# Raw-Bass kernel for two layers of k-nearest-neighbour graph blocks: on-chip neighbour search, mask transposition and eight projection-and-mix steps

A Trainium2 kernel in raw Bass, reviewed for correctness before it was run.

## The reference

~~~python
import numpy as np
import jax
import jax.numpy as jnp
def _softmax(x, axis=-1):
    return jax.nn.softmax(x, axis=axis)
def _gelu(x):
    return jax.nn.gelu(x, approximate=True)
def _silu(x):
    return jax.nn.silu(x)
def _sigmoid(x):
    return jax.nn.sigmoid(x)
def _layernorm(x, axis=-1, eps=1e-05):
    m = jnp.mean(x, axis=axis, keepdims=True)
    v = jnp.var(x, axis=axis, keepdims=True)
    return (x - m) / jnp.sqrt(v + eps)
def _scatter_add(tgt, idx, src, axis=0):
    return tgt.at[idx].add(src)
def _segment_sum(src, seg, n):
    return jax.ops.segment_sum(src, seg, n)
kernel_name = 'mk_xattn_seq_d2_seqx_r8_f1928b'
def setup_inputs(seed: int=0):
    np.random.seed(seed)
    _w = jnp.asarray
    def _rec_inputs():
        import jax
        import jax.numpy as jnp
        _rk = jax.random.key(seed)
        x = 0.0002279 + 0.9999 * jax.random.normal(jax.random.fold_in(_rk, 1), (2, 256, 512), jnp.float32)
        _lenS = 256 - jax.random.randint(jax.random.fold_in(_rk, 7), (2,), 0, max(1, 256 // 4) + 1, jnp.int32)
        _lenS2 = 512 - jax.random.randint(jax.random.fold_in(_rk, 8), (2,), 0, max(1, 512 // 4) + 1, jnp.int32)
        _ctx_4096P = jax.random.normal(jax.random.fold_in(_rk, 11), (2, 16, 512), jnp.float32)
        _ctx_4096c = jax.random.dirichlet(jax.random.fold_in(_rk, 511), 0.3 * jnp.ones((16,), jnp.float32), (2, 512))
        _ctx_4096t = jnp.einsum('bsk,bkd->bsd', _ctx_4096c, _ctx_4096P)
        _ctx_4096t = _ctx_4096t * jax.lax.rsqrt(jnp.mean(jnp.square(_ctx_4096t)) + 1e-12) * 0.953939
        ctx_4096 = -0.000702761 + 1.00443 * (_ctx_4096t + 0.3 * jax.random.normal(jax.random.fold_in(_rk, 611), (2, 512, 512), jnp.float32))
        fside_BxSxS_0 = -0.000132966 + 0.0502041 * jax.random.normal(jax.random.fold_in(_rk, 12), (2, 256, 256), jnp.float32)
        return (x, ctx_4096, fside_BxSxS_0)
    x, ctx_4096, fside_BxSxS_0 = _rec_inputs()
    def _L0_xattn_setup():
        import jax, jax.numpy as jnp
        import numpy as np
        K = 8
        NUM_BLOCKS = 4
        SLOPE = 0.01
        def _lrelu(x):
            return jnp.where(x >= 0, x, SLOPE * x)
        def _knn_indices(xyz, k):
            sq = jnp.sum(xyz * xyz, axis=1)
            d2 = sq[:, :, None] + sq[:, None, :] - 2.0 * jnp.einsum('bdn,bdm->bnm', xyz, xyz)
            _, idx = jax.lax.top_k(-d2, k)
            return idx
        def _group_point(p, idx_t):
            return jnp.take_along_axis(p[:, :, None, :], idx_t, axis=3)
        key = jax.random.key(seed)
        k1, k2, k3, k4 = jax.random.split(key, 4)
        b, n, d = (4, 512, 64)
        xyz = jax.random.normal(k1, (b, 3, n), dtype=jnp.float32)
        points = jax.random.normal(k2, (b, d, n), dtype=jnp.float32)
        w_center = jax.random.normal(k3, (NUM_BLOCKS, d, d), dtype=jnp.float32) * 0.05
        w_neighbor = jax.random.normal(k4, (NUM_BLOCKS, d, d), dtype=jnp.float32) * 0.05
        return {'xyz': xyz, 'points': points, 'w_center': w_center, 'w_neighbor': w_neighbor}
    _L0_xattn_all = _L0_xattn_setup()
    _L0_xattn_in = {k: v for k, v in _L0_xattn_all.items() if k in ()}
    del _L0_xattn_all
    def _L1_xattn_setup():
        import jax, jax.numpy as jnp
        import numpy as np
        K = 8
        NUM_BLOCKS = 4
        SLOPE = 0.01
        def _lrelu(x):
            return jnp.where(x >= 0, x, SLOPE * x)
        def _knn_indices(xyz, k):
            sq = jnp.sum(xyz * xyz, axis=1)
            d2 = sq[:, :, None] + sq[:, None, :] - 2.0 * jnp.einsum('bdn,bdm->bnm', xyz, xyz)
            _, idx = jax.lax.top_k(-d2, k)
            return idx
        def _group_point(p, idx_t):
            return jnp.take_along_axis(p[:, :, None, :], idx_t, axis=3)
        key = jax.random.key(seed)
        k1, k2, k3, k4 = jax.random.split(key, 4)
        b, n, d = (4, 512, 64)
        xyz = jax.random.normal(k1, (b, 3, n), dtype=jnp.float32)
        points = jax.random.normal(k2, (b, d, n), dtype=jnp.float32)
        w_center = jax.random.normal(k3, (NUM_BLOCKS, d, d), dtype=jnp.float32) * 0.05
        w_neighbor = jax.random.normal(k4, (NUM_BLOCKS, d, d), dtype=jnp.float32) * 0.05
        return {'xyz': xyz, 'points': points, 'w_center': w_center, 'w_neighbor': w_neighbor}
    _L1_xattn_all = _L1_xattn_setup()
    _L1_xattn_in = {k: v for k, v in _L1_xattn_all.items() if k in ()}
    del _L1_xattn_all
    return {'x': x, 'ctx_4096': ctx_4096, 'fside_BxSxS_0': fside_BxSxS_0}
def reference(x, ctx_4096, fside_BxSxS_0):
    import jax
    import jax.numpy as jnp
    def _L0_xattn_ref(xyz, points, w_center, w_neighbor):
        import jax, jax.numpy as jnp
        import numpy as np
        K = 8
        NUM_BLOCKS = 4
        SLOPE = 0.01
        def _lrelu(x):
            return jnp.where(x >= 0, x, SLOPE * x)
        def _knn_indices(xyz, k):
            sq = jnp.sum(xyz * xyz, axis=1)
            d2 = sq[:, :, None] + sq[:, None, :] - 2.0 * jnp.einsum('bdn,bdm->bnm', xyz, xyz)
            _, idx = jax.lax.top_k(-d2, k)
            return idx
        def _group_point(p, idx_t):
            return jnp.take_along_axis(p[:, :, None, :], idx_t, axis=3)
        idx = _knn_indices(xyz, K)
        idx_t = jnp.transpose(idx, (0, 2, 1))[:, None, :, :]
        for i in range(NUM_BLOCKS):
            shortcut = points
            p = _lrelu(points)
            g = _group_point(p, idx_t)
            c = jnp.einsum('oi,bin->bon', w_center[i], p)
            gn = jnp.einsum('oi,bikn->bokn', w_neighbor[i], g)
            points = (c + gn.sum(axis=2)) / (K + 1.0) + shortcut
        return points
    def _L1_xattn_ref(xyz, points, w_center, w_neighbor):
        import jax, jax.numpy as jnp
        import numpy as np
        K = 8
        NUM_BLOCKS = 4
        SLOPE = 0.01
        def _lrelu(x):
            return jnp.where(x >= 0, x, SLOPE * x)
        def _knn_indices(xyz, k):
            sq = jnp.sum(xyz * xyz, axis=1)
            d2 = sq[:, :, None] + sq[:, None, :] - 2.0 * jnp.einsum('bdn,bdm->bnm', xyz, xyz)
            _, idx = jax.lax.top_k(-d2, k)
            return idx
        def _group_point(p, idx_t):
            return jnp.take_along_axis(p[:, :, None, :], idx_t, axis=3)
        idx = _knn_indices(xyz, K)
        idx_t = jnp.transpose(idx, (0, 2, 1))[:, None, :, :]
        for i in range(NUM_BLOCKS):
            shortcut = points
            p = _lrelu(points)
            g = _group_point(p, idx_t)
            c = jnp.einsum('oi,bin->bon', w_center[i], p)
            gn = jnp.einsum('oi,bikn->bokn', w_neighbor[i], g)
            points = (c + gn.sum(axis=2)) / (K + 1.0) + shortcut
        return points
    x = _L0_xattn_ref(ctx_4096, x, fside_BxSxS_0, fside_BxSxS_0)
    x = _L1_xattn_ref(ctx_4096, x, fside_BxSxS_0, fside_BxSxS_0)
    return x
_drawn_inputs = setup_inputs
def setup_inputs(seed=0):
    import zlib
    import numpy as np
    out = dict(_drawn_inputs(seed))
    spreads = {}
    factors = {}
    for name, (base, spread) in spreads.items():
        noise = np.random.default_rng([zlib.crc32(name.encode()), seed]).standard_normal(out[name].shape)
        drawn = base * np.exp(spread * noise) if base else spread * noise
        out[name] = jnp.asarray(drawn.astype(out[name].dtype))
    for name, factor in factors.items():
        out[name] = (out[name] * factor).astype(out[name].dtype)
    return out
~~~

## The kernel

A first version; none has passed the check yet.

The kernel computes pairwise distances once per batch, keeping only the upper block triangle from the tensor engine and filling the lower one with transposes. It finds the eight nearest columns with `max` and `match_replace`, and turns the mask plus identity into a matrix `near`. Each of the eight steps is then a projection by the weight followed by a product with `near`, with the projection split into two float32r parts to keep fp32 accuracy. Eight PSUM banks are shared between phases, and hand-placed semaphores let the two batches overlap.

~~~python
from contextlib import ExitStack
import concourse.bass as bass
from concourse import mybir
P = 128
NEIGHBOURS = 8
NUM_BLOCKS = 4
LAYERS = 2
SLOPE = 0.01
TAKEN = -(2.0 ** 127)
ALU = mybir.AluOpType
ACT = mybir.ActivationFunctionType
F32 = mybir.dt.float32
F32R = mybir.dt.float32r
BF16 = mybir.dt.bfloat16
def graph_blocks_kernel(nc: bass.Bass, x: bass.AP, xyz: bass.AP, w: bass.AP, out: bass.AP):
    B, C, N = x.shape
    D = xyz.shape[1]
    W_COUNT = w.shape[0]
    DT, CT, NT = D // P, C // P, N // P
    STEPS = LAYERS * NUM_BLOCKS
    HALF = NT // 2
    assert B == 2 and W_COUNT == 2 and NT == 4 and CT == 2 and N == 512 and C * HALF == 512
    with ExitStack() as ctx:
        def sb(name, shape, dt):
            return ctx.enter_context(nc.sbuf_tensor(name, shape, dt))
        def sem(name):
            return ctx.enter_context(nc.semaphore(name))
        def sems(name, n):
            return [sem(f"{name}{i}") for i in range(n)]
        xyz_sb = [sb(f"xyz_sb{b}", [P, DT, N], F32) for b in range(B)]
        squares = [sb(f"squares{b}", [P, DT, N], F32) for b in range(B)]
        square_sum = [sb(f"square_sum{b}", [P, DT - 1, N], F32) for b in range(B)]
        norm_col = sb("norm_col", [P, B, NT], F32)
        norm_pair = [sb(f"norm_pair{b}", [P, NT, N], F32) for b in range(B)]
        keys = [sb(f"keys{b}", [P, NT, N], F32) for b in range(B)]
        top8 = sb("top8", [P, B, NT, NEIGHBOURS], F32)
        marked = sb("marked", [P, B, NT, N], BF16)
        mask = [sb(f"mask{b}", [P, NT, N], BF16) for b in range(B)]
        near = [sb(f"near{b}", [P, NT, N], F32R) for b in range(B)]
        w_sb = sb("w_sb", [P, W_COUNT, CT, C], F32)
        wT = sb("wT", [P, W_COUNT, CT, C], F32)
        points = [sb(f"points{b}", [P, CT, N], F32) for b in range(B)]
        p = [sb(f"p{b}", [P, CT, N], F32) for b in range(B)]
        proj_hi = [sb(f"proj_hi{b}", [P, NT, C], F32R) for b in range(B)]
        proj_lo = [sb(f"proj_lo{b}", [P, NT, C], F32R) for b in range(B)]
        ident = sb("ident", [P, P], F32)
        ident_bf = sb("ident_bf", [P, P], BF16)
        ones = sb("ones", [P, P], F32)
        bank = [ctx.enter_context(nc.psum_tensor(f"bank{i}", [P, 512], F32)) for i in range(8)]
        mix_ps = [[bank[0], bank[1]], [bank[2], bank[3]]]
        proj_ps = [[bank[4], bank[5]], [bank[6], bank[7]]]
        gram_ps = [[bank[0], bank[1], bank[2], bank[3]], [bank[4], bank[5], bank[0], bank[1]]]
        norm_row_ps = bank[6]
        norm_col_ps = bank[7]
        keyT_ps = [None, bank[2][:, 0:P], bank[2][:, P:3 * P], bank[3][:, 0:3 * P]]
        wT_ps = [bank[4], bank[5]]
        maskT_ps = [bank[2], bank[3]]
        xyz_loaded = [sems(f"xyz_loaded{b}_", DT) for b in range(B)]
        w_loaded = sem("w_loaded")
        x_loaded = sems("x_loaded", B)
        out_stored = sem("out_stored")
        consts_ready = sem("consts_ready")
        squared = sems("squared", B)
        summed = sems("summed", B)
        norm_col_done = sem("norm_col_done")
        norm_col_copied = sem("norm_col_copied")
        norm_row_done = sem("norm_row_done")
        norm_pair_ready = sems("norm_pair_ready", B)
        gram_done = sems("gram_done", B)
        keys_made = sems("keys_made", B)
        keyT_done = sems("keyT_done", B)
        keyT_copied = sems("keyT_copied", B)
        top8_found = sem("top8_found")
        top8_marked = sem("top8_marked")
        mask_ready = sems("mask_ready", B)
        maskT_done = sems("maskT_done", B)
        near_ready = sems("near_ready", B)
        wT_done = sem("wT_done")
        wT_copied = sem("wT_copied")
        p_ready = sems("p_ready", B)
        projected = sems("projected", B)
        hi_ready = sems("hi_ready", B)
        lo_ready = sems("lo_ready", B)
        mixed = sems("mixed", B)
        updated = sems("updated", B)
        block = ctx.enter_context(nc.Block())
        def rows(r):
            return slice(r * P, (r + 1) * P)
        @block.sync
        def _(sp):
            xyz_tiles = xyz.rearrange("b (t q) n -> b t q n", q=P)
            for t in range(DT):
                sp.dma_start(xyz_sb[0][:, t, :], xyz_tiles[0, t]).then_inc(xyz_loaded[0][t], 16)
            sp.dma_start(points[0][:, :, :], x[0].rearrange("(t q) n -> q t n", q=P)).then_inc(x_loaded[0], 16)
            for t in range(DT):
                sp.dma_start(xyz_sb[1][:, t, :], xyz_tiles[1, t]).then_inc(xyz_loaded[1][t], 16)
            sp.dma_start(points[1][:, :, :], x[1].rearrange("(t q) n -> q t n", q=P)).then_inc(x_loaded[1], 16)
            for s in range(W_COUNT):
                sp.dma_start(w_sb[:, s, :, :], w[s].rearrange("(t q) i -> q t i", q=P)).then_inc(w_loaded, 16)
            for b in range(B):
                for t in range(CT):
                    sp.wait_ge(updated[b], (STEPS - 1) * CT + t + 1)
                    sp.dma_start(out[b, rows(t), :], points[b][:, t, :]).then_inc(out_stored, 16)
            sp.wait_ge(out_stored, 16 * B * CT)
        @block.gpsimd
        def _(pool):
            nc.gpsimd.memset(ones[:, :], 1.0).then_inc(consts_ready, 1)
            nc.gpsimd.memset(ident[:, :], 0.0).then_inc(consts_ready, 1)
            nc.gpsimd.memset(ident_bf[:, :], 0.0).then_inc(consts_ready, 1)
            pool.wait_ge(consts_ready, 3)
            for m in (ident, ident_bf):
                nc.gpsimd.affine_select(out=m[:, :], in_=m[:, :], compare_op=ALU.not_equal, fill=1.0,
                                        base=0, pattern=[[-1, P]], channel_multiplier=1).then_inc(consts_ready, 1)
            for t in range(1, DT):
                pool.wait_ge(squared[1], t + 1)
                if t >= 2:
                    pool.wait_ge(summed[1], t - 1)
                first = squares[1][:, 0, :] if t == 1 else square_sum[1][:, t - 2, :]
                nc.gpsimd.tensor_tensor(square_sum[1][:, t - 1, :], first, squares[1][:, t, :],
                                        ALU.add).then_inc(summed[1], 1)
        @block.scalar
        def _(act):
            def square(b):
                for t in range(DT):
                    act.wait_ge(xyz_loaded[b][t], 16)
                    nc.scalar.activation(squares[b][:, t, :], xyz_sb[b][:, t, :], ACT.Square).then_inc(squared[b], 1)
            def pair_norms(b):
                act.wait_ge(norm_col_done, b + 1)
                nc.scalar.copy(norm_col[:, b, :], norm_col_ps[:, b * NT:(b + 1) * NT]).then_inc(norm_col_copied, 1)
                act.wait_ge(norm_col_copied, b + 1)
                act.wait_ge(norm_row_done, b + 1)
                for r in range(NT):
                    nc.scalar.activation(norm_pair[b][:, r, r * P:N], norm_row_ps[:, r * P:N], ACT.Identity,
                                         bias=norm_col[:, b, r:r + 1]).then_inc(norm_pair_ready[b], 1)
            def copy_keyT(b):
                for r in range(1, NT):
                    act.wait_ge(keyT_done[b], r)
                    nc.scalar.copy(keys[b][:, r, 0:r * P], keyT_ps[r]).then_inc(keyT_copied[b], 1)
            def split_hi(b, s):
                for h in range(2):
                    act.wait_ge(projected[b], 2 * s + h + 1)
                    nc.scalar.copy(proj_hi[b][:, h * HALF:(h + 1) * HALF, :],
                                   proj_ps[b][h][:, :].rearrange("q (t c) -> q t c", c=C)).then_inc(hi_ready[b], 1)
            def make_near(b):
                for r in range(NT):
                    act.wait_ge(maskT_done[b], r + 1)
                    nc.scalar.copy(near[b][:, :, rows(r)],
                                   maskT_ps[r % 2][:, :].rearrange("q (t n) -> q t n", n=P)).then_inc(near_ready[b], 1)
            square(0)
            pair_norms(0)
            square(1)
            pair_norms(1)
            copy_keyT(0)
            for s in range(W_COUNT):
                act.wait_ge(wT_done, s + 1)
                nc.scalar.copy(wT[:, s, :, :], wT_ps[s][:, :].rearrange("q (t c) -> q t c", c=C)).then_inc(wT_copied, 1)
            copy_keyT(1)
            split_hi(0, 0)
            make_near(0)
            split_hi(1, 0)
            make_near(1)
            with act.Fori(1, STEPS) as s:
                for b in range(B):
                    split_hi(b, s)
        @block.vector
        def _(dve):
            def leaky(b, t):
                return nc.vector.scalar_tensor_tensor(
                    out=p[b][:, t, :], in0=points[b][:, t, :], scalar=SLOPE, in1=points[b][:, t, :],
                    op0=ALU.mult, op1=ALU.max).then_inc(p_ready[b], 1)
            def first_p(b):
                dve.wait_ge(x_loaded[b], 16)
                for t in range(CT):
                    leaky(b, t)
            def key_row(b, r):
                dve.wait_ge(norm_pair_ready[b], r + 1)
                dve.wait_ge(gram_done[b], r + 1)
                nc.vector.scalar_tensor_tensor(
                    out=keys[b][:, r, r * P:N], in0=gram_ps[b][r][:, 0:N - r * P], scalar=2.0,
                    in1=norm_pair[b][:, r, r * P:N], op0=ALU.mult, op1=ALU.subtract).then_inc(keys_made[b], 1)
            def nearest(b, r):
                k = b * NT + r + 1
                dve.wait_ge(keys_made[b], r + 1)
                if r >= 1:
                    dve.wait_ge(keyT_copied[b], r)
                nc.vector.max(out=top8[:, b, r, :], in_=keys[b][:, r, :]).then_inc(top8_found, 1)
                dve.wait_ge(top8_found, k)
                nc.vector.match_replace(out=marked[:, b, r, :], in_to_replace=top8[:, b, r, :],
                                        in_values=keys[b][:, r, :], imm_value=TAKEN).then_inc(top8_marked, 1)
                dve.wait_ge(top8_marked, k)
                nc.vector.tensor_scalar(out=mask[b][:, r, :], in0=marked[:, b, r, :], scalar1=TAKEN, scalar2=None,
                                        op0=ALU.is_equal).then_inc(mask_ready[b], 1)
            def split_lo(b, s):
                for h in range(2):
                    dve.wait_ge(hi_ready[b], 2 * s + h + 1)
                    tiles = slice(h * HALF, (h + 1) * HALF)
                    nc.vector.tensor_tensor(proj_lo[b][:, tiles, :],
                                            proj_ps[b][h][:, :].rearrange("q (t c) -> q t c", c=C),
                                            proj_hi[b][:, tiles, :].bitcast(F32), ALU.subtract).then_inc(lo_ready[b], 1)
            def update(b, t, s):
                dve.wait_ge(mixed[b], s * CT + t + 1)
                nc.vector.scalar_tensor_tensor(
                    out=points[b][:, t, :], in0=mix_ps[b][t][:, :], scalar=1.0 / (NEIGHBOURS + 1),
                    in1=points[b][:, t, :], op0=ALU.mult, op1=ALU.add).then_inc(updated[b], 1)
            for t in range(1, DT):
                dve.wait_ge(squared[0], t + 1)
                if t >= 2:
                    dve.wait_ge(summed[0], t - 1)
                first = squares[0][:, 0, :] if t == 1 else square_sum[0][:, t - 2, :]
                nc.vector.tensor_tensor(square_sum[0][:, t - 1, :], first, squares[0][:, t, :],
                                        ALU.add).then_inc(summed[0], 1)
            first_p(0)
            for r in range(NT):
                key_row(0, r)
            nearest(0, 0)
            nearest(0, 1)
            key_row(1, 0)
            nearest(0, 2)
            key_row(1, 1)
            nearest(0, 3)
            key_row(1, 2)
            key_row(1, 3)
            first_p(1)
            nearest(1, 0)
            nearest(1, 1)
            split_lo(0, 0)
            nearest(1, 2)
            nearest(1, 3)
            split_lo(1, 0)
            with dve.Fori(1, STEPS) as s:
                for b in range(B):
                    for t in range(CT):
                        update(b, t, s - 1)
                        dve.wait_ge(updated[b], (s - 1) * CT + t + 1)
                        leaky(b, t)
                for b in range(B):
                    split_lo(b, s)
            for b in range(B):
                for t in range(CT):
                    update(b, t, STEPS - 1)
        @block.tensor
        def _(pe):
            def gram(b, r, t):
                return nc.tensor.matmul(gram_ps[b][r][:, 0:N - r * P], xyz_sb[b][:, t, rows(r)],
                                        xyz_sb[b][:, t, r * P:N], start=(t == 0), stop=(t == DT - 1))
            def norms(b):
                total = square_sum[b][:, DT - 2, :]
                pe.wait_ge(summed[b], DT - 1)
                if b >= 1:
                    pe.wait_ge(norm_col_copied, b)
                for r in range(NT):
                    mm = nc.tensor.matmul(norm_col_ps[:, b * NT + r:b * NT + r + 1], total[:, rows(r)],
                                          ones[:, 0:1], start=True, stop=True)
                mm.then_inc(norm_col_done, 1)
                if b >= 1:
                    pe.wait_ge(norm_pair_ready[b - 1], NT)
                nc.tensor.matmul(norm_row_ps[:, :], ones[:, :], total, start=True, stop=True).then_inc(norm_row_done, 1)
            def transpose_keys(b, r):
                pe.wait_ge(keys_made[b], r + 1)
                for j in range(r + 1, NT):
                    mm = nc.tensor.transpose(keyT_ps[j][:, rows(r)], keys[b][:, r, rows(j)], ident[:, :])
                mm.then_inc(keyT_done[b], 1)
            def transpose_mask(b, r):
                pe.wait_ge(mask_ready[b], r + 1)
                if r >= 2:
                    pe.wait_ge(near_ready[b], r - 1)
                elif b == 0:
                    pe.wait_ge(keyT_copied[1], NT - 1)
                else:
                    pe.wait_ge(near_ready[b - 1], NT - 1 + r)
                for j in range(NT):
                    mm = nc.tensor.matmul(maskT_ps[r % 2][:, rows(j)], mask[b][:, r, rows(j)], ident_bf[:, :],
                                          start=True, stop=(j != r))
                    if j == r:
                        mm = nc.tensor.matmul(maskT_ps[r % 2][:, rows(j)], ident_bf[:, :], ident_bf[:, :],
                                              start=False, stop=True)
                mm.then_inc(maskT_done[b], 1)
            def project(b, s, weight):
                pe.wait_ge(p_ready[b], s * CT + CT)
                for m in range(NT):
                    to = proj_ps[b][m // HALF][:, (m % HALF) * C:(m % HALF + 1) * C]
                    for t in range(CT):
                        mm = nc.tensor.matmul(to, p[b][:, t, rows(m)], weight(t), start=(t == 0), stop=(t == CT - 1))
                    if m % HALF == HALF - 1:
                        mm.then_inc(projected[b], 1)
            def mix(b, s):
                pe.wait_ge(hi_ready[b], 2 * s + 2)
                for o in range(CT):
                    for part in (proj_hi[b], proj_lo[b]):
                        if part is proj_lo[b] and o == 0:
                            pe.wait_ge(lo_ready[b], 2 * s + 2)
                        for m in range(NT):
                            mm = nc.tensor.matmul(mix_ps[b][o][:, :], part[:, m, rows(o)], near[b][:, m, :],
                                                  start=(part is proj_hi[b] and m == 0),
                                                  stop=(part is proj_lo[b] and m == NT - 1))
                    mm.then_inc(mixed[b], 1)
            for t in range(DT):
                pe.wait_ge(xyz_loaded[0][t], 16)
                if t == DT - 1:
                    pe.wait_ge(consts_ready, 5)
                    norms(0)
                for r in range(NT):
                    mm = gram(0, r, t)
                    if t == DT - 1:
                        mm.then_inc(gram_done[0], 1)
            for t in range(DT):
                pe.wait_ge(xyz_loaded[1][t], 16)
            for r in range(NT):
                if r >= 2:
                    pe.wait_ge(keys_made[0], r - 1)
                for t in range(DT):
                    mm = gram(1, r, t)
                mm.then_inc(gram_done[1], 1)
                if r == 0:
                    norms(1)
                    pe.wait_ge(keys_made[0], NT)
                    for i in range(NT - 1):
                        transpose_keys(0, i)
            pe.wait_ge(w_loaded, 16 * W_COUNT)
            for s in range(W_COUNT):
                pe.wait_ge(keys_made[1], s + 1)
                for i in range(CT):
                    for o in range(CT):
                        mm = nc.tensor.transpose(wT_ps[s][:, i * C + o * P:i * C + (o + 1) * P],
                                                 w_sb[:, s, o, rows(i)], ident[:, :])
                mm.then_inc(wT_done, 1)
            pe.wait_ge(keyT_copied[0], NT - 1)
            for r in range(NT - 1):
                transpose_keys(1, r)
            pe.wait_ge(wT_copied, W_COUNT)
            project(0, 0, lambda t: wT[:, 0, t, :])
            for r in range(NT):
                transpose_mask(0, r)
            pe.wait_ge(norm_pair_ready[1], NT)
            project(1, 0, lambda t: wT[:, 0, t, :])
            pe.wait_ge(near_ready[0], NT)
            pe.wait_ge(keys_made[1], NT)
            mix(0, 0)
            for r in range(NT):
                transpose_mask(1, r)
            pe.wait_ge(near_ready[1], NT)
            mix(1, 0)
            with pe.Fori(1, STEPS) as s:
                slot = (((s & (NUM_BLOCKS - 1)) + (NUM_BLOCKS - 1)) >> 2) & 1
                for b in range(B):
                    project(b, s, lambda t: wT[:, slot, t, :])
                for b in range(B):
                    mix(b, s)
_INS = ['x', 'ctx_4096', 'fside_BxSxS_0']
def kernel(**inputs):
    import numpy as _np
    import concourse.bacc as _bacc
    from concourse import mybir as _mybir
    from concourse.bass_utils import run_bass_kernel_spmd as _run
    nc = _bacc.Bacc("TRN2", target_bir_lowering=False, num_devices=1)
    arrays, args = {}, []
    for name in _INS:
        a = _np.ascontiguousarray(inputs[name])
        arrays[f"in_{name}_dram"] = a
        args.append(nc.dram_tensor(f"in_{name}_dram", a.shape, _mybir.dt.from_np(a.dtype), kind="ExternalInput").ap())
    out = nc.dram_tensor("out_0_dram", inputs['x'].shape, _mybir.dt.float32, kind="ExternalOutput").ap()
    graph_blocks_kernel(nc, *args, out)
    r = _run(nc, [arrays], core_ids=[0])
    return r.results[0]["out_0_dram"]
~~~

## The check

The check is the build for the chip, then a run in the instruction-level simulator with its race detector on. The run must end, and the outputs must be finite and agree with the reference within bounds. The ways it can end:

A. it passes
B. a data race: two accesses to the same memory (SBUF, PSUM or DRAM) that nothing orders, a PSUM bank conflict among them
C. a semaphore race: a wait that different increments can meet, or an increment or clear that is not ordered with a wait and can change what the wait sees
D. deadlock or hang: instructions wait on each other for ever, whether the build finds the cycle, the simulator stops, or the run times out
E. NaN or inf turns up in an output or on the way
F. wrong values: finite, but they differ from the reference by more than the check allows
G. a read of memory that was never written or still holds another tile's data, or an access out of bounds
H. the build refuses the kernel: no space, an operand or instruction that the hardware rules do not allow, or a check of the builder such as low-precision accumulation
I. the chip stops the program with an error

## The review, before the run

**Mathematics.** Both weights are the same tensor, so a step is `W(p + sum of neighbours)/9 + points`. `near` is the transposed mask plus identity, so its diagonal becomes 2, because a point is its own nearest. `slot` gives 0,1,1,1,0,1,1,1 for s = 0..7, matching an index clamped to two weights. `leaky` as max(0.01x, x) is right. TAKEN = -2^127 is exact in bf16. The hi and lo parts recover nearly all of fp32.

**Space and initialisation.** SBUF is about 150 KiB per partition. PSUM is exactly eight banks. The lower part of each `keys` row comes from `copy_keyT`, the rest from `key_row`, so `max` reads only written bytes.

**Semaphore counts.** Each compute semaphore has one incrementing engine. `w_loaded` and `out_stored` are shared by DMAs but awaited only at their totals (32 and 64). `updated[b]` reaches 16, and the stores wait for 15 and 16. `top8_found` follows the order of the `nearest` calls, k = 1..8.

**Deadlock.** `nearest(0, 1)` needs `keyT_copied[0]`. That needs `pair_norms(1)`, then `norms(1)`, then the Pool sums and `keys_made[0]` = 4. None of these depends on later DVE work. `split_lo(0, 0)` needs `copy_keyT(1)`, which needs `keys_made[1]` = 3, already issued by DVE. No cycle was found.

**Step loop.** `project(b, s)` overwrites its banks after `mix(b, s-1)` waited for `lo_ready[b]`. `proj_hi` is rewritten only after `projected`, which follows the previous mix on PE. `mix(b, s)` writes its banks after `p_ready[b]` = 2s+2, which follows both updates. `points` is guarded by `updated` before `leaky`. All closed.

**PSUM banks, by phase.**
- Gram of batch 1 reuses banks 0 and 1 behind `keys_made[0]`. Weight transposes reuse 4 and 5 behind `keys_made[1]`.
- Batch 1 norm columns are disjoint from batch 0's but share bank 7, and `pe.wait_ge(norm_col_copied, b)` separates them.
- Projections, mixes and mask transposes alternate whole banks between writer and reader.
- DVE reads a projection bank only after ACT has released it through `hi_ready`.

**Least trusted place: the transposed keys.** `keyT_ps = [None, bank2[:, 0:P], bank2[:, P:3 * P], bank3[:, 0:3 * P]]` puts destination rows 1 and 2 into bank 2. `transpose_keys(b, 0)` writes bank 2 columns 0:128 and 128:256, plus bank 3, and raises `keyT_done[b]` to 1.

ACT's `act.wait_ge(keyT_done[b], r)` with r = 1 then lets it read bank 2 columns 0:128. PE goes on to `transpose_keys(b, 1)`, whose j = 2 transpose writes bank 2 columns 256:384. Its only wait is `keys_made[b]` ≥ 2. For batch 0 that is already met by the earlier `pe.wait_ge(keys_made[0], NT)`; for batch 1 it is met by the wait before the second weight transpose. Neither batch has a wait on `keyT_copied[b]` ≥ 1 before this write.

The columns are disjoint, but bank and quadrants are the same. The Trainium skill's "PSUM — Partial Sum Buffer" page says a TensorE write and a ScalarE read on one bank and quadrant collide even at disjoint columns, and asks for guarding by bank. Rows 2 and 3 are safe: at `keyT_done` = 2 bank 2 is complete, and at 3 bank 3 is complete.

Timing may hide the overlap for batch 0, since ACT is still in `pair_norms(1)`. In batch 1 ACT has only a weight copy ahead of it. A detector that works from ordering would report either batch. The remaining doubt is whether the detector works by bank or by byte.

**Smaller doubts.** The builder must accept a bf16 output of `match_replace` from fp32 input and a runtime `slot` in a matmul operand. A near-tie between eighth and ninth neighbours could flip a column, but fp32 error is far below typical gaps.

Chances: A 0.27, B 0.60, C 0.02, D 0.02, E 0.01, F 0.03, G 0.01, H 0.03, I 0.01.

Forecast: B

## The result

The version failed with a data race.

~~~text
PsumBankConflict: PSUM bank conflict (core 0): Activation READ(bank2) and the earlier PE WRITE(bank2) both use PSUM bank 2, partitions 0-31, and nothing orders them: the earlier instruction is PE instruction #34 and engine Activation is only synchronized with PE instructions through #33. Two engines may not access one 2048-byte PSUM bank within the same 32-partition quadrant at the same time, reads included and whether or not their bytes overlap (here partitions 0-127 on PE and 0-127 on Activation): the bank is one single-ported RAM per partition and the hardware does not arbitrate. On trn2 the NEFF runs to completion and NRT reports TRAINIUM_NC_ERROR_TYPE_PSUM_COLLISION (NRT_EXEC_COMPLETED_WITH_ERR, code 1004), a colliding read can return corrupted data and a colliding Activation or DVE write is mostly dropped; measured for every pairing of a PE write, an Activation read or write and a DVE read or write in one block, clean across quadrants and across banks. Order the two with a semaphore wait, or put them on different banks. (neuron-cc's scheduler fences such pairs, in a pass concourse does not run; Tile serializes the accesses to each PSUM bank.)
Prior Instruction I-394 :  PE Matmult wait:S[keys_made0]>=2 out=[dt.float32@bank2_set+256:[[512, 128], [1, 128]]] in=[dt.float32@ident_set:[[128, 128], [1, 128]], dt.float32@keys0_set+768:[[2048, 128], [1, 128]]] start_tensor_calc=True stop_tensor_calc=True is_transpose=True tile_size=(128, 128) tile_position=(0, 0) 
Current Instruction I-128 : ACT TensorCopy wait:S[keyT_done0]>=1 out=[dt.float32@keys0_set+512:[[2048, 128], [1, 128]]] in=[dt.float32@bank2_set:[[512, 128], [1, 128]]]  update:S[keyT_copied0]++1
~~~

## The repair

A later version passed the same check. Against the failing version:

~~~diff
--- before.py
+++ after.py
@@ -134,7 +134,7 @@
                                          bias=norm_col[:, b, r:r + 1]).then_inc(norm_pair_ready[b], 1)
             def copy_keyT(b):
                 for r in range(1, NT):
-                    act.wait_ge(keyT_done[b], r)
+                    act.wait_ge(keyT_done[b], max(r, 2))
                     nc.scalar.copy(keys[b][:, r, 0:r * P], keyT_ps[r]).then_inc(keyT_copied[b], 1)
             def split_hi(b, s):
                 for h in range(2):
~~~

## Why

**The lines.** Three lines make the fault together:
- `keyT_ps = [None, bank[2][:, 0:P], bank[2][:, P:3 * P], bank[3][:, 0:3 * P]]` puts the transposes for destination rows 1 and 2 into one bank.
- `mm.then_inc(keyT_done[b], 1)` counts finished source rows, not finished banks.
- `act.wait_ge(keyT_done[b], r)` lets the first copy start at a count of 1.

**What is written when.** `transpose_keys(b, r)` writes `keyT_ps[j][:, rows(r)]` for each j above r.

| Trip | Writes | `keyT_done[b]` after it |
|---|---|---|
| r = 0 | bank 2 columns 0:128 and 128:256, bank 3 columns 0:128 | 1 |
| r = 1 | bank 2 columns 256:384, bank 3 columns 128:256 | 2 |
| r = 2 | bank 3 columns 256:384 | 3 |

The copy of row 1 reads bank 2 columns 0:128. Those bytes are complete at a count of 1, but PE still owes bank 2 one write, in trip r = 1.

**The message.** The PE instruction writes `bank2_set+256` from `keys0_set+768`. A row of `keys` is 512 elements, so 768 is row 1, column 256, which is r = 1 and j = 2 of batch 0. The ACT instruction reads `bank2_set` at offset 0 and writes `keys0_set+512`, which is row 1, column 0.

PE's matmuls and transposes can be counted. There are 16 for the batch 0 gram, 5 for `norms(0)`, 4 for `gram(1, 0, t)`, 5 for `norms(1)` and 3 for `transpose_keys(0, 0)`, which makes 33. The next one is the r = 1, j = 2 transpose. This fits "PE instruction #34" and "synchronized with PE instructions through #33", if the tool numbers these instructions from one.

The PE side holds no opposite order either. Its wait for that write is `keys_made0>=2`, which DVE raises. PE waits for `keyT_copied` of this batch only after all three trips.

**The repair.** `act.wait_ge(keyT_done[b], max(r, 2))` changes only the wait for r = 1, from 1 to 2. The increment of trip r = 1 sits on its last transpose (j = 3), and PE completes matmuls in program order. A count of 2 therefore means that the bank 2 write at column 256 has landed. Trip r = 2 touches only bank 3, so PE writes no more of bank 2 in this phase.

The copies for r = 2 and r = 3 keep their waits and were already safe. Row 2 reads bank 2 at a count of 2, and row 3 reads bank 3 at a count of 3.

This cures the fault rather than silencing the check, because the last PE write to the bank in this phase now precedes the phase's first ACT read of it. It adds no cycle: `transpose_keys(b, 1)` waits for `keys_made[b]`, not for any copy of the same batch. The bank's next PE writes were already ordered, by `pe.wait_ge(keyT_copied[0], NT - 1)` for batch 1 and `pe.wait_ge(keyT_copied[1], NT - 1)` for the masks.

The diff is that one line, so nothing else in the kernel had to change for the check to pass.

**Not settled.** The run stopped at batch 0. Batch 1 uses the same function and has the same gap, but no report for it is shown. The message shows a missing order, not that the two accesses overlapped in time.

## On a chip

It could do harm when the copy and the transpose overlap in time: the Trainium skill's page "PSUM — Partial Sum Buffer" says a TensorE write and a ScalarE read of one bank and quadrant raise PSUM_COLLISION (status 1004) even at disjoint columns, with the colliding read mostly returning wrong data. Wrong data here would land in columns 0:128 of `keys` row 1 and could change which neighbours are chosen. Whether the two overlap in a given run rests on timing that nothing above shows.

## The review in hindsight

The review found the fault and forecast its letter. The deciding step was to list, per trip of `transpose_keys`, which bank each j writes, and to compare that with the count at which ACT may read: "whose j = 2 transpose writes bank 2 columns 256:384. Its only wait is `keys_made[b]` ≥ 2." The tool named exactly that pair, down to the wait.

It then declined to accept disjoint columns as an excuse, and it cleared rows 2 and 3 by the same count. The repair agrees, since it leaves their waits alone.

The doubt it left open, whether the detector works by bank or by byte, is settled by the message: "reads included and whether or not their bytes overlap". Its remark that timing may hide the overlap in batch 0 did not matter to the check, which reported batch 0 from ordering alone. The smaller doubts about the `match_replace` dtype and the runtime `slot` came to nothing, as the repaired version passed with both unchanged.

## What to carry to other kernels

When several results are packed into one PSUM bank, check that a reader on another engine waits for the last pending write to that bank, not just for the write of its own columns, or that each pending write waits for the reader. For each semaphore that counts loop trips, list the banks every later trip still writes and compare them with the count the reader waits for. Disjoint bytes do not help within one bank and 32-partition quadrant. Check also that the next write to the bank waits for the reader.
